# First full DLRM tower kernel: embedding gather, pairwise bilinear products in split float32r, and a three-layer top MLP pipelined across tiles in raw Bass

A Trainium2 kernel in raw Bass, reviewed for correctness before it was run.

## The reference

~~~python
import numpy as np
import jax
import jax.numpy as jnp
def _softmax(x, axis=-1):
    return jax.nn.softmax(x, axis=axis)
def _gelu(x):
    return jax.nn.gelu(x, approximate=True)
def _silu(x):
    return jax.nn.silu(x)
def _sigmoid(x):
    return jax.nn.sigmoid(x)
def _layernorm(x, axis=-1, eps=1e-05):
    m = jnp.mean(x, axis=axis, keepdims=True)
    v = jnp.var(x, axis=axis, keepdims=True)
    return (x - m) / jnp.sqrt(v + eps)
def _scatter_add(tgt, idx, src, axis=0):
    return tgt.at[idx].add(src)
def _segment_sum(src, seg, n):
    return jax.ops.segment_sum(src, seg, n)
kernel_name = 'mk_dlrm_tower_d1_rec_r8_52ee7f'
def setup_inputs(seed: int=0):
    np.random.seed(seed)
    _w = jnp.asarray
    def _rec_inputs():
        import jax
        import jax.numpy as jnp
        _tk = jax.random.key(seed)
        dense_ctx = jax.random.normal(jax.random.fold_in(_tk, 190), (2048, 16), jnp.float32)
        ids = jnp.stack([jax.random.randint(jax.random.fold_in(_tk, 200 + f), (2048,), 0, v, jnp.int32) for f, v in enumerate([1000, 1000, 1250, 1250, 12500, 1000, 125000, 125000, 1000, 125000, 1000, 125000, 1250, 125000, 1250, 125000, 1000, 1000, 125000, 12500, 12500, 1250, 1000, 1250, 1250, 1250, 1250, 1250, 12500, 12500, 1250, 1000, 1250, 1000, 1000, 12500, 1000, 1000, 1000, 1250])], axis=1)
        tbl_0 = 0.05 * jax.random.normal(jax.random.fold_in(_tk, 500 + 0), (1000, 32), jnp.float32)
        tbl_1 = 0.05 * jax.random.normal(jax.random.fold_in(_tk, 500 + 1), (1000, 32), jnp.float32)
        tbl_2 = 0.05 * jax.random.normal(jax.random.fold_in(_tk, 500 + 2), (1250, 32), jnp.float32)
        tbl_3 = 0.05 * jax.random.normal(jax.random.fold_in(_tk, 500 + 3), (1250, 32), jnp.float32)
        tbl_4 = 0.05 * jax.random.normal(jax.random.fold_in(_tk, 500 + 4), (12500, 32), jnp.float32)
        tbl_5 = 0.05 * jax.random.normal(jax.random.fold_in(_tk, 500 + 5), (1000, 32), jnp.float32)
        tbl_6 = 0.05 * jax.random.normal(jax.random.fold_in(_tk, 500 + 6), (125000, 32), jnp.float32)
        tbl_7 = 0.05 * jax.random.normal(jax.random.fold_in(_tk, 500 + 7), (125000, 32), jnp.float32)
        tbl_8 = 0.05 * jax.random.normal(jax.random.fold_in(_tk, 500 + 8), (1000, 32), jnp.float32)
        tbl_9 = 0.05 * jax.random.normal(jax.random.fold_in(_tk, 500 + 9), (125000, 32), jnp.float32)
        tbl_10 = 0.05 * jax.random.normal(jax.random.fold_in(_tk, 500 + 10), (1000, 32), jnp.float32)
        tbl_11 = 0.05 * jax.random.normal(jax.random.fold_in(_tk, 500 + 11), (125000, 32), jnp.float32)
        tbl_12 = 0.05 * jax.random.normal(jax.random.fold_in(_tk, 500 + 12), (1250, 32), jnp.float32)
        tbl_13 = 0.05 * jax.random.normal(jax.random.fold_in(_tk, 500 + 13), (125000, 32), jnp.float32)
        tbl_14 = 0.05 * jax.random.normal(jax.random.fold_in(_tk, 500 + 14), (1250, 32), jnp.float32)
        tbl_15 = 0.05 * jax.random.normal(jax.random.fold_in(_tk, 500 + 15), (125000, 32), jnp.float32)
        tbl_16 = 0.05 * jax.random.normal(jax.random.fold_in(_tk, 500 + 16), (1000, 32), jnp.float32)
        tbl_17 = 0.05 * jax.random.normal(jax.random.fold_in(_tk, 500 + 17), (1000, 32), jnp.float32)
        tbl_18 = 0.05 * jax.random.normal(jax.random.fold_in(_tk, 500 + 18), (125000, 32), jnp.float32)
        tbl_19 = 0.05 * jax.random.normal(jax.random.fold_in(_tk, 500 + 19), (12500, 32), jnp.float32)
        tbl_20 = 0.05 * jax.random.normal(jax.random.fold_in(_tk, 500 + 20), (12500, 32), jnp.float32)
        tbl_21 = 0.05 * jax.random.normal(jax.random.fold_in(_tk, 500 + 21), (1250, 32), jnp.float32)
        tbl_22 = 0.05 * jax.random.normal(jax.random.fold_in(_tk, 500 + 22), (1000, 32), jnp.float32)
        tbl_23 = 0.05 * jax.random.normal(jax.random.fold_in(_tk, 500 + 23), (1250, 32), jnp.float32)
        tbl_24 = 0.05 * jax.random.normal(jax.random.fold_in(_tk, 500 + 24), (1250, 32), jnp.float32)
        tbl_25 = 0.05 * jax.random.normal(jax.random.fold_in(_tk, 500 + 25), (1250, 32), jnp.float32)
        tbl_26 = 0.05 * jax.random.normal(jax.random.fold_in(_tk, 500 + 26), (1250, 32), jnp.float32)
        tbl_27 = 0.05 * jax.random.normal(jax.random.fold_in(_tk, 500 + 27), (1250, 32), jnp.float32)
        tbl_28 = 0.05 * jax.random.normal(jax.random.fold_in(_tk, 500 + 28), (12500, 32), jnp.float32)
        tbl_29 = 0.05 * jax.random.normal(jax.random.fold_in(_tk, 500 + 29), (12500, 32), jnp.float32)
        tbl_30 = 0.05 * jax.random.normal(jax.random.fold_in(_tk, 500 + 30), (1250, 32), jnp.float32)
        tbl_31 = 0.05 * jax.random.normal(jax.random.fold_in(_tk, 500 + 31), (1000, 32), jnp.float32)
        tbl_32 = 0.05 * jax.random.normal(jax.random.fold_in(_tk, 500 + 32), (1250, 32), jnp.float32)
        tbl_33 = 0.05 * jax.random.normal(jax.random.fold_in(_tk, 500 + 33), (1000, 32), jnp.float32)
        tbl_34 = 0.05 * jax.random.normal(jax.random.fold_in(_tk, 500 + 34), (1000, 32), jnp.float32)
        tbl_35 = 0.05 * jax.random.normal(jax.random.fold_in(_tk, 500 + 35), (12500, 32), jnp.float32)
        tbl_36 = 0.05 * jax.random.normal(jax.random.fold_in(_tk, 500 + 36), (1000, 32), jnp.float32)
        tbl_37 = 0.05 * jax.random.normal(jax.random.fold_in(_tk, 500 + 37), (1000, 32), jnp.float32)
        tbl_38 = 0.05 * jax.random.normal(jax.random.fold_in(_tk, 500 + 38), (1000, 32), jnp.float32)
        tbl_39 = 0.05 * jax.random.normal(jax.random.fold_in(_tk, 500 + 39), (1250, 32), jnp.float32)
        _rk = jax.random.fold_in(_tk, 7)
        W_top1 = 0.0354441 * jax.random.normal(jax.random.fold_in(_tk, 801), (796, 512), jnp.float32)
        W_top2 = 0.0441942 * jax.random.normal(jax.random.fold_in(_tk, 802), (512, 256), jnp.float32)
        W_top3 = 0.0625 * jax.random.normal(jax.random.fold_in(_tk, 803), (256, 1), jnp.float32)
        b_top1 = jnp.zeros((512,), jnp.float32)
        b_top2 = jnp.zeros((256,), jnp.float32)
        return (dense_ctx, ids, tbl_0, tbl_1, tbl_2, tbl_3, tbl_4, tbl_5, tbl_6, tbl_7, tbl_8, tbl_9, tbl_10, tbl_11, tbl_12, tbl_13, tbl_14, tbl_15, tbl_16, tbl_17, tbl_18, tbl_19, tbl_20, tbl_21, tbl_22, tbl_23, tbl_24, tbl_25, tbl_26, tbl_27, tbl_28, tbl_29, tbl_30, tbl_31, tbl_32, tbl_33, tbl_34, tbl_35, tbl_36, tbl_37, tbl_38, tbl_39, W_top1, b_top1, W_top2, b_top2, W_top3)
    dense_ctx, ids, tbl_0, tbl_1, tbl_2, tbl_3, tbl_4, tbl_5, tbl_6, tbl_7, tbl_8, tbl_9, tbl_10, tbl_11, tbl_12, tbl_13, tbl_14, tbl_15, tbl_16, tbl_17, tbl_18, tbl_19, tbl_20, tbl_21, tbl_22, tbl_23, tbl_24, tbl_25, tbl_26, tbl_27, tbl_28, tbl_29, tbl_30, tbl_31, tbl_32, tbl_33, tbl_34, tbl_35, tbl_36, tbl_37, tbl_38, tbl_39, W_top1, b_top1, W_top2, b_top2, W_top3 = _rec_inputs()
    def _L0_rec_setup():
        import itertools
        import jax, jax.numpy as jnp
        import numpy as np
        B, F, D = (512, 40, 32)
        P = F * (F - 1) // 2
        def _pair_indices(num_fields):
            pairs = np.array(list(itertools.combinations(range(num_fields), 2)), dtype=np.int32)
            return (pairs[:, 0], pairs[:, 1])
        key = jax.random.key(seed)
        k1, k2 = jax.random.split(key)
        x = jax.random.normal(k1, (B, F, D), dtype=jnp.float32)
        W = jax.random.normal(k2, (P, D, D), dtype=jnp.float32) * 0.05
        return {'x': x, 'W': W}
    _L0_rec_all = _L0_rec_setup()
    _L0_rec_in = {k: v for k, v in _L0_rec_all.items() if k in ('W',)}
    del _L0_rec_all
    return {'dense_ctx': dense_ctx, 'ids': ids, 'tbl_0': tbl_0, 'tbl_1': tbl_1, 'tbl_2': tbl_2, 'tbl_3': tbl_3, 'tbl_4': tbl_4, 'tbl_5': tbl_5, 'tbl_6': tbl_6, 'tbl_7': tbl_7, 'tbl_8': tbl_8, 'tbl_9': tbl_9, 'tbl_10': tbl_10, 'tbl_11': tbl_11, 'tbl_12': tbl_12, 'tbl_13': tbl_13, 'tbl_14': tbl_14, 'tbl_15': tbl_15, 'tbl_16': tbl_16, 'tbl_17': tbl_17, 'tbl_18': tbl_18, 'tbl_19': tbl_19, 'tbl_20': tbl_20, 'tbl_21': tbl_21, 'tbl_22': tbl_22, 'tbl_23': tbl_23, 'tbl_24': tbl_24, 'tbl_25': tbl_25, 'tbl_26': tbl_26, 'tbl_27': tbl_27, 'tbl_28': tbl_28, 'tbl_29': tbl_29, 'tbl_30': tbl_30, 'tbl_31': tbl_31, 'tbl_32': tbl_32, 'tbl_33': tbl_33, 'tbl_34': tbl_34, 'tbl_35': tbl_35, 'tbl_36': tbl_36, 'tbl_37': tbl_37, 'tbl_38': tbl_38, 'tbl_39': tbl_39, 'W_top1': W_top1, 'b_top1': b_top1, 'W_top2': W_top2, 'b_top2': b_top2, 'W_top3': W_top3, 'L0_rec_W': _L0_rec_in['W']}
def reference(dense_ctx, ids, tbl_0, tbl_1, tbl_2, tbl_3, tbl_4, tbl_5, tbl_6, tbl_7, tbl_8, tbl_9, tbl_10, tbl_11, tbl_12, tbl_13, tbl_14, tbl_15, tbl_16, tbl_17, tbl_18, tbl_19, tbl_20, tbl_21, tbl_22, tbl_23, tbl_24, tbl_25, tbl_26, tbl_27, tbl_28, tbl_29, tbl_30, tbl_31, tbl_32, tbl_33, tbl_34, tbl_35, tbl_36, tbl_37, tbl_38, tbl_39, W_top1, b_top1, W_top2, b_top2, W_top3, L0_rec_W):
    import jax
    import jax.numpy as jnp
    def _L0_rec_ref(x, W):
        import itertools
        import jax, jax.numpy as jnp
        import numpy as np
        B, F, D = (512, 40, 32)
        P = F * (F - 1) // 2
        def _pair_indices(num_fields):
            pairs = np.array(list(itertools.combinations(range(num_fields), 2)), dtype=np.int32)
            return (pairs[:, 0], pairs[:, 1])
        fi, fj = _pair_indices(x.shape[1])
        S = W + jnp.swapaxes(W, 1, 2)
        xi = x[:, fi, :]
        xj = x[:, fj, :]
        out = jnp.einsum('bpd,pde,bpe->bp', xi, S, xj)
        return out
    e = jnp.stack([tbl_0[ids[:, 0]], tbl_1[ids[:, 1]], tbl_2[ids[:, 2]], tbl_3[ids[:, 3]], tbl_4[ids[:, 4]], tbl_5[ids[:, 5]], tbl_6[ids[:, 6]], tbl_7[ids[:, 7]], tbl_8[ids[:, 8]], tbl_9[ids[:, 9]], tbl_10[ids[:, 10]], tbl_11[ids[:, 11]], tbl_12[ids[:, 12]], tbl_13[ids[:, 13]], tbl_14[ids[:, 14]], tbl_15[ids[:, 15]], tbl_16[ids[:, 16]], tbl_17[ids[:, 17]], tbl_18[ids[:, 18]], tbl_19[ids[:, 19]], tbl_20[ids[:, 20]], tbl_21[ids[:, 21]], tbl_22[ids[:, 22]], tbl_23[ids[:, 23]], tbl_24[ids[:, 24]], tbl_25[ids[:, 25]], tbl_26[ids[:, 26]], tbl_27[ids[:, 27]], tbl_28[ids[:, 28]], tbl_29[ids[:, 29]], tbl_30[ids[:, 30]], tbl_31[ids[:, 31]], tbl_32[ids[:, 32]], tbl_33[ids[:, 33]], tbl_34[ids[:, 34]], tbl_35[ids[:, 35]], tbl_36[ids[:, 36]], tbl_37[ids[:, 37]], tbl_38[ids[:, 38]], tbl_39[ids[:, 39]]], axis=1)
    z = _L0_rec_ref(e, L0_rec_W)
    z = z.reshape(z.shape[0], -1)
    h = jnp.concatenate([z, dense_ctx], axis=1)
    h = jnp.maximum(h @ W_top1 + b_top1, 0.0)
    h = jnp.maximum(h @ W_top2 + b_top2, 0.0)
    y = h @ W_top3
    return y
_drawn_inputs = setup_inputs
def setup_inputs(seed=0):
    import zlib
    import numpy as np
    out = dict(_drawn_inputs(seed))
    spreads = {'b_top1': (0.0, 0.1), 'b_top2': (0.0, 0.1)}
    factors = {'tbl_0': 8.0,
     'tbl_1': 8.0,
     'tbl_2': 8.0,
     'tbl_3': 7.435,
     'tbl_4': 7.811,
     'tbl_5': 7.666,
     'tbl_6': 8.0,
     'tbl_7': 7.752,
     'tbl_8': 7.629,
     'tbl_9': 7.367,
     'tbl_10': 7.732,
     'tbl_11': 8.0,
     'tbl_12': 7.426,
     'tbl_13': 7.823,
     'tbl_14': 7.858,
     'tbl_15': 8.0,
     'tbl_16': 8.0,
     'tbl_17': 7.489,
     'tbl_18': 8.0,
     'tbl_19': 8.0,
     'tbl_20': 7.614,
     'tbl_21': 8.0,
     'tbl_22': 7.884,
     'tbl_23': 7.144,
     'tbl_24': 8.0,
     'tbl_25': 8.0,
     'tbl_26': 7.58,
     'tbl_27': 8.0,
     'tbl_28': 7.849,
     'tbl_29': 7.954,
     'tbl_30': 7.918,
     'tbl_31': 7.133,
     'tbl_32': 8.0,
     'tbl_33': 7.99,
     'tbl_34': 7.835,
     'tbl_35': 7.559,
     'tbl_36': 8.0,
     'tbl_37': 8.0,
     'tbl_38': 8.0,
     'tbl_39': 7.747}
    for name, (base, spread) in spreads.items():
        noise = np.random.default_rng([zlib.crc32(name.encode()), seed]).standard_normal(out[name].shape)
        drawn = base * np.exp(spread * noise) if base else spread * noise
        out[name] = jnp.asarray(drawn.astype(out[name].dtype))
    for name, factor in factors.items():
        out[name] = (out[name] * factor).astype(out[name].dtype)
    return out
~~~

## The kernel

A first version; none has passed the check yet.

The kernel symmetrises the 780 pair matrices once, splits them into high and low float32r parts and keeps them stacked on 128 partitions, so one matmul contracts all four hi/lo cross terms. For each 128-row tile it gathers 40 embeddings, splits them on ScalarE and VectorE, transposes them on TensorE, multiplies by the stacked matrices, and multiplies the result by the partner field on VectorE. The sum over the embedding dimension is shared between a VectorE reduction and accumulating identity matmuls, which also transpose z. The top MLP of the previous tile runs in the gaps of the current tile, and two tiles are unrolled per loop trip.

~~~python
import concourse.bass as bass
from concourse import mybir
from contextlib import ExitStack
F32 = mybir.dt.float32
F32R = mybir.dt.float32r
I32 = mybir.dt.int32
ALU = mybir.AluOpType
ACT = mybir.ActivationFunctionType
AX = mybir.AxisListType
def dlrm_tower_program(nc, ids, tables, pair_w, dense_t, w1, b1, w2, b2, w3, out):
    BATCH, FIELDS = ids.shape
    PAIRS, DIM, _ = pair_w.shape
    B = 128
    TILES = BATCH // B
    NDENSE = dense_t.shape[0]
    H1, H2 = w1.shape[1], w2.shape[1]
    M1, M2 = H1 // 128, H2 // 128
    row_start = [0]
    for i in range(FIELDS - 1):
        row_start.append(row_start[-1] + FIELDS - 1 - i)
    CH = 32
    BANK = 16
    CHUNKS = -(-PAIRS // CH)
    GRP = 128
    CPG = GRP // CH
    FULL = PAIRS // GRP
    REST = PAIRS - FULL * GRP
    GROUPS = FULL + 1
    E_DVE = 15
    SUMS = DIM - E_DVE + 1
    UNIT = 8
    UNITS = FIELDS // UNIT
    BATCHF = 4
    BATCHES = FIELDS // BATCHF
    def pieces(lo, hi, cut):
        at = lo
        while at < hi:
            i = max(r for r in range(FIELDS - 1) if row_start[r] <= at)
            end = min(hi, row_start[i + 1], (at // cut + 1) * cut)
            yield i, at, end
            at = end
    def chunk(c):
        return c * CH, min((c + 1) * CH, PAIRS)
    UNIT_SLOT = [0, 2, 6, 10, 14]
    BATCH_SLOT = [0, 1, 4, 5, 8, 9, 12, 13, 16, 17]
    TOP1_SLOT = 5
    TOP2_SLOT = 20
    TOP3_SLOT = 24
    part_len = [SUMS // 4 + (k < SUMS % 4) for k in range(4)]
    part_at = [sum(part_len[:k]) for k in range(5)]
    K1 = FULL + 1
    top1_steps = [(m, k) for m in range(M1) for k in range(K1)]
    top2_steps = [(m, k) for m in range(M2) for k in range(M1)]
    QUARTERS = 128 // DIM
    QP = PAIRS // QUARTERS
    PIECE = 39
    NPIECE = QP // PIECE
    PC = PIECE * DIM
    with ExitStack() as ctx:
        def sb(name, shape, dt=F32):
            return ctx.enter_context(nc.sbuf_tensor(name, shape, dt))
        def ps(name, shape):
            return ctx.enter_context(nc.psum_tensor(name, shape, F32))
        def sem(name):
            return ctx.enter_context(nc.semaphore(name))
        s_stack = sb("s_stack", [128, PAIRS * DIM], F32R)
        products = sb("products", [128, 2, GRP * DIM])
        products_rest = sb("products_rest", [128, REST * DIM])
        x_rows = [sb(f"x_rows{h}", [128, FIELDS * DIM]) for h in range(2)]
        x_split = sb("x_split", [128, 2, UNIT, 4, DIM], F32R)
        x_stack = sb("x_stack", [128, FIELDS, B], F32R)
        ids_sb = [sb(f"ids_sb{h}", [128, FIELDS], I32) for h in range(2)]
        partial = sb("partial", [128, 2, GRP])
        partial_rest = sb("partial_rest", [128, REST])
        z_t = sb("z_t", [128, 2, K1, B])
        h1_t = sb("h1_t", [128, M1, B])
        h2_t = sb("h2_t", [128, M2, B])
        y_row = sb("y_row", [1, 2, B])
        w1_sb = sb("w1_sb", [128, K1, H1])
        w2_sb = sb("w2_sb", [128, M1, H2])
        w3_sb = sb("w3_sb", [128, M2])
        b1_sb = sb("b1_sb", [128, M1])
        b2_sb = sb("b2_sb", [128, M2])
        ident = sb("ident", [128, 128])
        ident_r = sb("ident_r", [128, 128], F32R)
        room = products[:, :, :].rearrange("p a n -> p (a n)")
        w_in = [room[:, k * PC:(k + 1) * PC] for k in range(2)]
        s_sum = room[:, 2 * PC:3 * PC]
        s_hi = [room[:, (3 + k) * PC:(4 + k) * PC].bitcast(F32R) for k in range(2)]
        s_lo = room[:, 5 * PC:6 * PC].bitcast(F32R)
        prod_ps = [ps(f"prod_ps{k}", [128, CH * DIM]) for k in range(2)]
        xt_ps = ps("xt_ps", [128, BATCHF, B])
        z_ps = [ps(f"z_ps{k}", [128, 4, B]) for k in range(2)]
        top_ps = ps("top_ps", [128, 4, B])
        ids_loaded = [sem(f"ids_loaded{h}") for h in range(2)]
        x_gathered = [sem(f"x_gathered{h}") for h in range(2)]
        dense_loaded = [sem(f"dense_loaded{h}") for h in range(2)]
        w_loaded = [sem(f"w_loaded{k}") for k in range(2)]
        w_turned = sem("w_turned")
        s_summed = sem("s_summed")
        s_hi_made = sem("s_hi_made")
        s_lo_made = sem("s_lo_made")
        s_placed = sem("s_placed")
        s_placed_hi = [sem(f"s_placed_hi{k}") for k in range(2)]
        gathers_begun = sem("gathers_begun")
        ids_begun = sem("ids_begun")
        weights_loaded = sem("weights_loaded")
        ident_made = sem("ident_made")
        ident_r_made = sem("ident_r_made")
        hi_made = sem("hi_made")
        lo_made = sem("lo_made")
        split_made = sem("split_made")
        xt_made = sem("xt_made")
        x_stacked = sem("x_stacked")
        t_made = sem("t_made")
        multiplied = sem("multiplied")
        part_summed = sem("part_summed")
        z_summed = sem("z_summed")
        z_stored = sem("z_stored")
        l1_summed = sem("l1_summed")
        h1_stored = sem("h1_stored")
        l2_summed = sem("l2_summed")
        h2_stored = sem("h2_stored")
        y_summed = sem("y_summed")
        y_stored = sem("y_stored")
        y_written = [sem(f"y_written{h}") for h in range(2)]
        def after(it, h, per_tile, n):
            return it * (2 * per_tile) + (h * per_tile + n)
        def wait(engine, semaphore, value):
            if not isinstance(value, int) or value > 0:
                engine.wait_ge(semaphore, value)
        block = ctx.enter_context(nc.Block())
        @block.sync
        def _(sp):
            def place_lo(sp, k):
                sp.wait_ge(s_lo_made, k + 1)
                for q in range(QUARTERS):
                    at = (q * QP + k * PIECE) * DIM
                    for r in (2, 3):
                        sp.dma_start(s_stack[r * DIM:(r + 1) * DIM, at:at + PC].bitcast(F32),
                                     s_lo[q * DIM:(q + 1) * DIM, :].bitcast(F32)).then_inc(s_placed, 16)
            for h in range(2):
                sp.dma_start(ids_sb[h][:, :], ids[h * B:(h + 1) * B, :]).then_inc(ids_loaded[h], 16)
            w_view = pair_w.rearrange("(q p) d e -> q d p e", q=QUARTERS)
            for k in range(NPIECE):
                if k >= 2:
                    sp.wait_ge(s_summed, k - 1)
                for q in range(QUARTERS):
                    sp.dma_start(
                        w_in[k % 2][q * DIM:(q + 1) * DIM, :].rearrange("d (p e) -> d p e", e=DIM),
                        w_view[q, :, k * PIECE:(k + 1) * PIECE, :]).then_inc(w_loaded[k % 2], 16)
                if k >= 1:
                    place_lo(sp, k - 1)
            place_lo(sp, NPIECE - 1)
            def tile(it, h):
                row = it * (2 * B) + h * B
                if not isinstance(it, int):
                    row = sp.snap(row)
                    sp.wait_ge(x_gathered[h], it * (16 * FIELDS))
                    sp.sem_inc(ids_begun, 1)
                    sp.dma_start(ids_sb[h][:, :], ids[bass.ds(row, B), :]).then_inc(ids_loaded[h], 16)
                if not isinstance(it, int):
                    sp.wait_ge(l1_summed, after(it, h, M1, -M1))
                    sp.sem_inc(ids_begun, 1)
                sp.dma_start(z_t[REST:REST + NDENSE, h, FULL, :],
                             dense_t[:, bass.ds(row, B)]).then_inc(dense_loaded[h], 16)
            tile(0, 0)
            tile(0, 1)
            with sp.Fori(1, TILES // 2) as it:
                tile(it, 0)
                tile(it, 1)
        @block.gpsimd
        def _(pool):
            nc.gpsimd.memset(ident[:, :], 1.0).then_inc(ident_made, 1)
            pool.wait_ge(ident_made, 1)
            nc.gpsimd.affine_select(out=ident[:, :], in_=ident[:, :], compare_op=ALU.is_equal, fill=0.0,
                                    base=0, pattern=[[1, 128]], channel_multiplier=-1).then_inc(ident_made, 1)
            def tile(it, h):
                wait(pool, multiplied, after(it, h, CHUNKS, -CHUNKS))
                pool.wait_ge(ids_loaded[h], (it + 1) * 16)
                pool.sem_inc(gathers_begun, 1)
                for f in range(FIELDS):
                    pool.indirect_dma_start(
                        x_rows[h][:, f * DIM:(f + 1) * DIM], None, tables[f],
                        bass.IndirectOffsetOnAxis(ap=ids_sb[h][:, f:f + 1], axis=0)).then_inc(x_gathered[h], 16)
            tile(0, 0)
            tile(0, 1)
            with pool.Fori(1, TILES // 2) as it:
                tile(it, 0)
                tile(it, 1)
        @block.scalar
        def _(act):
            act.dma_start(w1_sb[:, 0:FULL, :],
                          w1[0:FULL * GRP, :].rearrange("(k p) n -> p k n", p=128)).then_inc(weights_loaded, 16)
            act.dma_start(w1_sb[0:REST + NDENSE, FULL, :], w1[FULL * GRP:, :]).then_inc(weights_loaded, 16)
            act.dma_start(w2_sb[:, :, :], w2.rearrange("(k p) n -> p k n", p=128)).then_inc(weights_loaded, 16)
            act.dma_start(w3_sb[:, :], w3[:, :]).then_inc(weights_loaded, 16)
            act.dma_start(b1_sb[:, :], b1[:, :]).then_inc(weights_loaded, 16)
            act.dma_start(b2_sb[:, :], b2[:, :]).then_inc(weights_loaded, 16)
            act.wait_ge(ident_made, 2)
            nc.scalar.activation(ident_r[:, :], ident[:, :], ACT.Copy).then_inc(ident_r_made, 1)
            for k in range(NPIECE):
                act.wait_ge(s_summed, k + 1)
                if k >= 2:
                    act.wait_ge(s_placed_hi[k % 2], (k // 2) * 16 * 2 * QUARTERS)
                    act.wait_ge(s_lo_made, k - 1)
                nc.scalar.activation(s_hi[k % 2], s_sum, ACT.Copy).then_inc(s_hi_made, 1)
                act.wait_ge(s_hi_made, k + 1)
                for q in range(QUARTERS):
                    at = (q * QP + k * PIECE) * DIM
                    for r in (0, 1):
                        act.dma_start(s_stack[r * DIM:(r + 1) * DIM, at:at + PC].bitcast(F32),
                                      s_hi[k % 2][q * DIM:(q + 1) * DIM, :].bitcast(F32)).then_inc(s_placed_hi[k % 2], 16)
            def field_view(h, u):
                return x_rows[h][:, u * UNIT * DIM:(u + 1) * UNIT * DIM].rearrange("p (f d) -> p f d", d=DIM)
            def split_unit(it, h, u):
                s = (UNITS * h + u) % 2
                if u == 0:
                    act.wait_ge(x_gathered[h], (it + 1) * (16 * FIELDS))
                wait(act, xt_made, after(it, h, BATCHES, 2 * (u - 1)))
                nc.scalar.activation(x_split[:, s, :, 0::2, :],
                                     field_view(h, u).unsqueeze(2).to_broadcast([128, UNIT, 2, DIM]),
                                     ACT.Copy).then_inc(hi_made, 1)
                act.wait_ge(lo_made, after(it, h, UNITS, u + 1))
                nc.scalar.activation(x_split[:, s, :, 3, :], x_split[:, s, :, 1, :],
                                     ACT.Copy).then_inc(split_made, 1)
            def stack_batch(it, h, b):
                act.wait_ge(xt_made, after(it, h, BATCHES, b + 1))
                nc.scalar.activation(x_stack[:, b * BATCHF:(b + 1) * BATCHF, :], xt_ps[:, :, :],
                                     ACT.Copy).then_inc(x_stacked, 1)
            def store_z(it, h, g):
                act.wait_ge(z_summed, after(it, h, GROUPS, g + 1))
                if g == 0:
                    wait(act, l1_summed, after(it, h, M1, -M1))
                if g < FULL:
                    nc.scalar.activation(z_t[:, h, g, :], z_ps[g % 2][:, 0, :], ACT.Copy).then_inc(z_stored, 1)
                else:
                    nc.scalar.activation(z_t[0:REST, h, g, :], z_ps[FULL % 2][0:REST, 0, :], ACT.Copy).then_inc(z_stored, 1)
            def store_h1(it, h, m):
                act.wait_ge(l1_summed, after(it, h, M1, M1))
                nc.scalar.activation(h1_t[:, m, :], top_ps[:, m, :], ACT.Relu,
                                     bias=b1_sb[:, m:m + 1]).then_inc(h1_stored, 1)
            def store_h2(it, h, m):
                act.wait_ge(l2_summed, after(it, h, M2, M2))
                nc.scalar.activation(h2_t[:, m, :], top_ps[:, m, :], ACT.Relu,
                                     bias=b2_sb[:, m:m + 1]).then_inc(h2_stored, 1)
            def store_y(it, h, row):
                act.wait_ge(y_summed, after(it, h, 1, 1))
                wait(act, y_written[h], it * 16)
                nc.scalar.activation(y_row[0:1, h, :], top_ps[0:1, 2, :], ACT.Copy).then_inc(y_stored, 1)
                act.wait_ge(y_stored, after(it, h, 1, 1))
                act.dma_start(out[bass.ds(row, B), :].rearrange("b o -> o b"),
                              y_row[0:1, h, :]).then_inc(y_written[h], 16)
            top1_end = TOP1_SLOT + (K1 * M1 - 1) // 2
            top2_end = TOP2_SLOT + (M1 * M2 - 1) // 2
            def tile(it, h, before):
                for s in range(CHUNKS):
                    if s in UNIT_SLOT:
                        split_unit(it, h, UNIT_SLOT.index(s))
                    if s in BATCH_SLOT:
                        stack_batch(it, h, BATCH_SLOT.index(s))
                    if before and s == 3:
                        store_z(*before[:2], FULL - 1)
                        store_z(*before[:2], FULL)
                    if s >= 8 and s % 4 == 0:
                        store_z(it, h, s // 4 - 2)
                    if before:
                        if s == top1_end:
                            act.wait_ge(weights_loaded, 16 * 6)
                            for m in range(M1):
                                store_h1(*before[:2], m)
                        if s == top2_end:
                            for m in range(M2):
                                store_h2(*before[:2], m)
                        if s == TOP3_SLOT:
                            store_y(*before)
            tile(0, 0, None)
            tile(0, 1, (0, 0, 0))
            with act.Fori(1, TILES // 2) as it:
                tile(it, 0, (it - 1, 1, it * (2 * B) - B))
                tile(it, 1, (it, 0, it * (2 * B)))
            last = TILES // 2 - 1
            store_z(last, 1, FULL - 1)
            store_z(last, 1, FULL)
            for m in range(M1):
                store_h1(last, 1, m)
            for m in range(M2):
                store_h2(last, 1, m)
            store_y(last, 1, BATCH - B)
            for h in range(2):
                act.wait_ge(y_written[h], 16 * (TILES // 2))
        @block.vector
        def _(dve):
            for k in range(NPIECE):
                dve.wait_ge(w_loaded[k % 2], 16 * QUARTERS * (k // 2 + 1))
                if k >= 1:
                    dve.wait_ge(s_hi_made, k)
                    dve.wait_ge(s_lo_made, k)
                nc.vector.transpose(s_sum, w_in[k % 2]).then_inc(w_turned, 1)
                dve.wait_ge(w_turned, k + 1)
                nc.vector.tensor_tensor(s_sum, s_sum, w_in[k % 2], ALU.add).then_inc(s_summed, 1)
                dve.wait_ge(s_summed, k + 1)
                dve.wait_ge(s_hi_made, k + 1)
                if k >= 1:
                    dve.wait_ge(s_placed, k * 16 * 2 * QUARTERS)
                nc.vector.tensor_tensor(s_lo, s_sum, s_hi[k % 2].bitcast(F32), ALU.subtract).then_inc(s_lo_made, 1)
            def low_part(it, h, u):
                s = (UNITS * h + u) % 2
                if u == 0:
                    dve.wait_ge(x_gathered[h], (it + 1) * (16 * FIELDS))
                dve.wait_ge(hi_made, after(it, h, UNITS, u + 1))
                nc.vector.tensor_tensor(
                    x_split[:, s, :, 1, :],
                    x_rows[h][:, u * UNIT * DIM:(u + 1) * UNIT * DIM].rearrange("p (f d) -> p f d", d=DIM),
                    x_split[:, s, :, 0, :].bitcast(F32), ALU.subtract).then_inc(lo_made, 1)
            def multiply(it, h, c):
                lo, hi = chunk(c)
                g = c // CPG
                if c % CPG == 0 and g < FULL:
                    wait(dve, z_summed, after(it, h, GROUPS, g - 1 if g >= 2 else g - 2))
                if g == FULL:
                    wait(dve, z_summed, after(it, h, GROUPS, 0))
                dve.wait_ge(t_made, after(it, h, CHUNKS, c + 1))
                for i, a, b in pieces(lo, hi, CH):
                    j = i + 1 + a - row_start[i]
                    if g < FULL:
                        at = (a - g * GRP) * DIM
                        dst = products[:, g % 2, at:at + (b - a) * DIM]
                    else:
                        dst = products_rest[:, (a - lo) * DIM:(b - lo) * DIM]
                    last = nc.vector.tensor_tensor(
                        dst, prod_ps[(CHUNKS * h + c) % 2][:, (a - lo) * DIM:(b - lo) * DIM],
                        x_rows[h][:, j * DIM:(j + b - a) * DIM], ALU.mult)
                last.then_inc(multiplied, 1)
            def sum_part(it, h, g):
                dve.wait_ge(multiplied, after(it, h, CHUNKS, min(CPG * (g + 1), CHUNKS)))
                if g < FULL:
                    wait(dve, z_summed, after(it, h, GROUPS, g - 1 if g >= 2 else g - 2))
                    nc.vector.tensor_reduce(
                        partial[:, g % 2, :],
                        products[:, g % 2, :].rearrange("p (n e) -> p n e", e=DIM)[:, :, 0:E_DVE],
                        AX.X, ALU.add).then_inc(part_summed, 1)
                else:
                    nc.vector.tensor_reduce(
                        partial_rest[:, :], products_rest[:, :].rearrange("p (n e) -> p n e", e=DIM),
                        AX.X, ALU.add).then_inc(part_summed, 1)
            def tile(it, h, before):
                low_part(it, h, 0)
                if before:
                    sum_part(*before, FULL - 1)
                    sum_part(*before, FULL)
                for c in range(CHUNKS):
                    multiply(it, h, c)
                    if c in UNIT_SLOT[1:]:
                        low_part(it, h, UNIT_SLOT.index(c))
                    if c >= CPG and c % CPG == 0 and c // CPG <= FULL - 1:
                        sum_part(it, h, c // CPG - 1)
            tile(0, 0, None)
            tile(0, 1, (0, 0))
            with dve.Fori(1, TILES // 2) as it:
                tile(it, 0, (it - 1, 1))
                tile(it, 1, (it, 0))
            sum_part(TILES // 2 - 1, 1, FULL - 1)
            sum_part(TILES // 2 - 1, 1, FULL)
        @block.tensor
        def _(pe):
            def turn_batch(it, h, b):
                u = b * BATCHF // UNIT
                s = (UNITS * h + u) % 2
                pe.wait_ge(split_made, after(it, h, UNITS, u + 1))
                wait(pe, x_stacked, after(it, h, BATCHES, b))
                for k in range(BATCHF):
                    f = (b * BATCHF + k) % UNIT
                    last = nc.tensor.matmul(xt_ps[:, k, :],
                                            x_split[:, s, f, :, :].rearrange("p r d -> p (r d)"),
                                            ident_r[:, :], start=True, stop=True)
                last.then_inc(xt_made, 1)
            def row_products(it, h, c):
                lo, hi = chunk(c)
                wait(pe, multiplied, after(it, h, CHUNKS, c - 1))
                waited = -1
                for i, a, b in pieces(lo, hi, BANK):
                    if i // BATCHF > waited:
                        waited = i // BATCHF
                        pe.wait_ge(x_stacked, after(it, h, BATCHES, waited + 1))
                    last = nc.tensor.matmul(
                        prod_ps[(CHUNKS * h + c) % 2][:, (a - lo) * DIM:(b - lo) * DIM],
                        x_stack[:, i, :], s_stack[:, a * DIM:b * DIM], start=True, stop=True)
                last.then_inc(t_made, 1)
            def sum_group(it, h, g, part):
                if part == 0:
                    pe.wait_ge(multiplied, after(it, h, CHUNKS, CPG * (g + 1)))
                    wait(pe, z_stored, after(it, h, GROUPS, g - 1 if g >= 2 else -g))
                p = products[:, g % 2, :].rearrange("p (n e) -> p n e", e=DIM)
                for n in range(part_at[part], part_at[part + 1]):
                    if n < SUMS - 1:
                        lhs = p[:, :, E_DVE + n]
                    else:
                        pe.wait_ge(part_summed, after(it, h, GROUPS, g + 1))
                        lhs = partial[:, g % 2, :]
                    last = nc.tensor.matmul(z_ps[g % 2][:, 0, :], lhs, ident[:, :],
                                            start=(n == 0), stop=(n == SUMS - 1))
                if part == 3:
                    last.then_inc(z_summed, 1)
            def sum_rest(it, h):
                pe.wait_ge(part_summed, after(it, h, GROUPS, GROUPS))
                pe.wait_ge(z_stored, after(it, h, GROUPS, FULL - 1))
                nc.tensor.matmul(z_ps[FULL % 2][0:REST, 0, :], partial_rest[:, :], ident[:, :],
                                 start=True, stop=True).then_inc(z_summed, 1)
            def layer1(it, h, step):
                m, k = top1_steps[step]
                if step == 0:
                    pe.wait_ge(weights_loaded, 16 * 6)
                    pe.wait_ge(dense_loaded[h], (it + 1) * 16)
                    pe.wait_ge(z_stored, after(it, h, GROUPS, GROUPS))
                    wait(pe, y_stored, after(it, h, 1, 0))
                rows = 128 if k < FULL else REST + NDENSE
                last = nc.tensor.matmul(top_ps[:, m, :], w1_sb[0:rows, k, m * 128:(m + 1) * 128],
                                        z_t[0:rows, h, k, :], start=(k == 0), stop=(k == K1 - 1))
                if k == K1 - 1:
                    last.then_inc(l1_summed, 1)
            def layer2(it, h, step):
                m, k = top2_steps[step]
                if step == 0:
                    pe.wait_ge(h1_stored, after(it, h, M1, M1))
                last = nc.tensor.matmul(top_ps[:, m, :], w2_sb[:, k, m * 128:(m + 1) * 128],
                                        h1_t[:, k, :], start=(k == 0), stop=(k == M1 - 1))
                if k == M1 - 1:
                    last.then_inc(l2_summed, 1)
            def layer3(it, h):
                pe.wait_ge(h2_stored, after(it, h, M2, M2))
                for k in range(M2):
                    last = nc.tensor.matmul(top_ps[0:1, 2, :], w3_sb[:, k:k + 1], h2_t[:, k, :],
                                            start=(k == 0), stop=(k == M2 - 1))
                last.then_inc(y_summed, 1)
            def tile(it, h, before):
                for s in range(CHUNKS):
                    if s in BATCH_SLOT:
                        turn_batch(it, h, BATCH_SLOT.index(s))
                    row_products(it, h, s)
                    if before and s < 4:
                        sum_group(*before, FULL - 1, s)
                    if before and s == 3:
                        sum_rest(*before)
                    if s >= 5:
                        sum_group(it, h, (s - 5) // 4, (s - 5) % 4)
                    if before:
                        for n in range(2 * (s - TOP1_SLOT), 2 * (s - TOP1_SLOT) + 2):
                            if 0 <= n < len(top1_steps):
                                layer1(*before, n)
                        for n in range(2 * (s - TOP2_SLOT), 2 * (s - TOP2_SLOT) + 2):
                            if 0 <= n < len(top2_steps):
                                layer2(*before, n)
                        if s == TOP3_SLOT:
                            layer3(*before)
            pe.wait_ge(ident_made, 2)
            pe.wait_ge(ident_r_made, 1)
            pe.wait_ge(s_placed, NPIECE * 16 * 2 * QUARTERS)
            pe.wait_ge(s_placed_hi[0], -(-NPIECE // 2) * 16 * 2 * QUARTERS)
            pe.wait_ge(s_placed_hi[1], (NPIECE // 2) * 16 * 2 * QUARTERS)
            tile(0, 0, None)
            tile(0, 1, (0, 0))
            with pe.Fori(1, TILES // 2) as it:
                tile(it, 0, (it - 1, 1))
                tile(it, 1, (it, 0))
            last_tile = (TILES // 2 - 1, 1)
            for part in range(4):
                sum_group(*last_tile, FULL - 1, part)
            sum_rest(*last_tile)
            for n in range(len(top1_steps)):
                layer1(*last_tile, n)
            for n in range(len(top2_steps)):
                layer2(*last_tile, n)
            layer3(*last_tile)
N_TABLES = 40
def kernel(**inputs):
    import numpy as _np
    import concourse.bacc as _bacc
    from concourse import mybir as _mybir
    from concourse.bass_utils import run_bass_kernel_spmd as _run
    nc = _bacc.Bacc("TRN2", target_bir_lowering=False, num_devices=1)
    arrays = {}
    def dram(name, a):
        a = _np.ascontiguousarray(a)
        arrays[name] = a
        return nc.dram_tensor(name, a.shape, _mybir.dt.from_np(a.dtype), kind="ExternalInput").ap()
    ids = dram("ids_dram", inputs["ids"])
    tables = [dram(f"tbl_{f}_dram", inputs[f"tbl_{f}"]) for f in range(N_TABLES)]
    pair_w = dram("pair_w_dram", inputs["L0_rec_W"])
    dense_t = dram("dense_t_dram", _np.asarray(inputs["dense_ctx"]).T)
    w1, w2 = (dram(f"{n}_dram", inputs[n]) for n in ("W_top1", "W_top2"))
    b1, b2, w3 = (dram(f"{n}_dram", _np.asarray(inputs[n]).reshape(-1, 128).T)
                  for n in ("b_top1", "b_top2", "W_top3"))
    out = nc.dram_tensor("out_0_dram", (ids.shape[0], 1), _mybir.dt.float32, kind="ExternalOutput").ap()
    dlrm_tower_program(nc, ids, tables, pair_w, dense_t, w1, b1, w2, b2, w3, out)
    r = _run(nc, [arrays], core_ids=[0])
    return r.results[0]["out_0_dram"]
~~~

## The check

The check is the build for the chip, then a run in the instruction-level simulator with its race detector on. The run must end, and the outputs must be finite and agree with the reference within bounds. The ways it can end:

A. it passes
B. a data race: two accesses to the same memory (SBUF, PSUM or DRAM) that nothing orders, a PSUM bank conflict among them
C. a semaphore race: a wait that different increments can meet, or an increment or clear that is not ordered with a wait and can change what the wait sees
D. deadlock or hang: instructions wait on each other for ever, whether the build finds the cycle, the simulator stops, or the run times out
E. NaN or inf turns up in an output or on the way
F. wrong values: finite, but they differ from the reference by more than the check allows
G. a read of memory that was never written or still holds another tile's data, or an access out of bounds
H. the build refuses the kernel: no space, an operand or instruction that the hardware rules do not allow, or a check of the builder such as low-precision accumulation
I. the chip stops the program with an error

## The review, before the run

Write T = 2·it + h. `after(it, h, n, x)` is then n·T + x, so all the counts become linear in the tile number.

**Space.** SBUF adds up to about 205,200 bytes per partition: `s_stack` 99,840, `products` 32,768, `x_stack` 20,480, `w1_sb` 14,336, and the rest. The Trainium skill (SBUF page) gives roughly 208 KiB usable, so this fits with little to spare. PSUM is 2+2+1+1+1+1 = 8 banks. The setup views in `room` end at 6·1248 = 7488 of 8192.

**Setup.**
- `w_in` is reloaded after `s_summed >= k-1`, when the add of piece k-2 has finished.
- `s_sum` is overwritten after `s_hi_made >= k` and `s_lo_made >= k`.
- `s_lo` is reused after `s_placed >= 128k`, with exactly 8 DMAs per piece.
- `s_hi` parity waits are 128·(k//2). TensorE waits for 640, 384 and 256 in total, which match 5, 3 and 2 pieces.
- The first `multiply` overwrites `room` only after `t_made`, which follows those waits.

**x path.**
- `x_split` slot U%2 is rewritten after `xt_made >= 10T+2(u-1)`, which is exactly unit U-2. VectorE's low part inherits that through `hi_made`.
- `x_stack` has one buffer. ScalarE overwrites batch b only after `xt_made >= 10T+b+1`, from a TensorE instruction issued after all of tile T-1's `row_products`. That is safe through in-order matmul completion.
- `x_rows[h]` is regathered after `multiplied >= 25(T-1)`. ScalarE's reads are covered through `hi_made`, then `low_part`, then `multiplied`.
- `ids_sb[h]` is reloaded after `x_gathered >= 640·it`.

**Products and z.**
- `prod_ps` parity (25h+c)%2 equals global chunk parity, and the wait 25T+c-1 covers chunk c-2.
- `products` and `partial` wait for group g-2. For g = 0 and 1 the values 7T-2 and 7T-1 name groups 4 and 5 of the previous tile, the correct slot owners.
- `z_ps` waits 7T+g-1, 7T and 7T-1 are right. `sum_rest` waits for group 4, the last user of bank 0.
- `products_rest` and `partial_rest` are protected by `z_summed >= 7T` at chunk 24.
- One accumulation group is open per bank at a time in `z_ps` and `top_ps`.

**Top layers.** Each `top_ps` read waits for all matmuls of its layer, and the next layer waits for all stores. This leaves no ScalarE/TensorE bank overlap. The dense DMA and `store_z` wait for `l1_summed >= 4(T-1)`, which is tile T-2. `y_written` reaches 128 for each h.

**Deadlock.** The slots were walked in order.
- ScalarE slot 2 needs `low_part(1)`, which follows chunk 2 and needs only TensorE slot 2.
- ScalarE slot 3 needs TensorE slot 3, whose `part_summed` comes from VectorE's tile prologue.
- TensorE slot 5 needs ScalarE slot 3.
- Fields 4, 8, 12, …, 36 are first needed in chunks 4, 8, 12, 15, 18, 20, 22, 23 and 24, always later than their batch slots.

No cycle was found, and the epilogue orders match across engines.

**Shared DMA semaphores.** `x_gathered`, `w_loaded` and `s_placed` are waited on only at full totals, and the next batch is issued behind a consumer of that wait.

**Indices and numerics.** `row_start` has 40 entries and ends at 780. `part_at` is 0, 5, 10, 14, 18, so e = 15..31 plus the partial are each counted once. The r order of `x_split` (hi, lo, hi, lo) against `s_stack` (hi, hi, lo, lo) gives all four cross terms. The last `w1` block uses 28 rows, all written. The VectorE block transpose gives each pair's own transpose, because each pair's matrix is one 32×32 block.

**Least trusted place.** `s_stack` is read by float32r matmuls but is filled by DMAs through `.bitcast(F32)` on both sides. The DMA page of the Trainium skill says a float32r destination always counts as a cast, which HWDGE cannot do, so the bitcast is needed. The bits were already rounded by ScalarE and VectorE. A builder that demands a rounding producer for each float32r operand could still refuse it. Register-valued waits and the snapped row index are a smaller build risk.

Chances: A 57, B 8, C 3, D 4, E 1, F 4, G 3, H 19, I 1.

Forecast: A

## The result

The version passed the check.

## Why

The version passed the build, the simulator and the race detector. Below, T is the tile number 2·it + h. `after(it, h, n, x)` is then n·T + x, so each count is linear across the two peeled tiles and the seven loop trips. The slips named here were not run.

**Product banks.** `row_products` waits on `after(it, h, CHUNKS, c - 1)`. With G = 25T + c, a count of G − 1 means VectorE has finished chunk G − 2, the previous user of `prod_ps[(CHUNKS * h + c) % 2]`. With `c - 2`, TensorE could write banks that VectorE is still reading.

**Products.** For g ≥ 2, `multiply` waits for `z_summed` at 7T + g − 1, which is group g − 2 complete. This wait is needed. In slot 8 TensorE issues `row_products(8)` first and part 3 of group 0 after it, so `t_made` for chunk 8 does not cover those reads. With `g - 2`, chunk 8 could overwrite `products` slot 0 under them. For g = 0 and 1 TensorE's program order also covers the reuse, because the older group's matmuls precede the row products.

**Tile seam.** Group 5 and the rest of tile T − 1 are summed in slots 0 to 3 of tile T. On VectorE, `sum_part(*before, FULL - 1)` stands before the chunk loop, and `multiply` of chunk 4, which waits for `z_summed` at 7T − 1, stands after it. TensorE reaches that count in slot 3, and what it needs from VectorE for it (that `sum_part`, the first low part and chunks 0 and 1) all stands before chunk 4. If `sum_part` stood after the chunk loop, chunk 4 would be the earlier instruction and wait for TensorE, while TensorE waited for the `sum_part` behind chunk 4: a deadlock.

**Gathered rows.** The gather waits for `multiplied` at 25(T − 1), so tile T − 2 has finished with `x_rows[h]`. Its ScalarE reads are covered through `hi_made`, `low_part` and `multiplied`. With `-2 * CHUNKS` the gather could land under the last chunks of tile T − 2.

**The single `x_stack`.** `stack_batch` waits for `xt_made`, set by a matmul that follows every row product of tile T − 1 on TensorE. The Trainium skill (TensorE page) states that matmuls complete in program order. Later batches are stacked before their fields are needed: field 4 starts at pair 150, in chunk 4, and its batch is in slot 1.

**Setup views in `products`.** VectorE's first product waits for `t_made`. TensorE issues no row product before the placement totals 640, 384 and 256, which are 5, 3 and 2 pieces of eight DMAs at 16 each. Without the two `s_placed_hi` waits, products could overwrite `s_hi` while DMAs read it, and matmuls could read unplaced `s_stack`.

**DMA counts.** `x_gathered[h]` is waited on only at multiples of 640. The next gathers need ids that SP loads after its own wait on the previous total, so no later increment can fill an earlier wait. `w_loaded` and `s_placed` follow the same pattern.

**Values.** The hi, lo, hi, lo rows of `x_split` meet the hi, hi, lo, lo rows of `s_stack`, so all four cross terms enter. The part bounds 0, 5, 10, 14, 18 count e = 15 to 31 and the VectorE partial once each.

The pass also shows that the build accepts DMA through `.bitcast(F32)` views into the float32r `s_stack`. It does not show the size of the numerical error or how near it lies to the bound, nor which waits are redundant, since no run leaves one out.

## On a chip

The simulator pass leaves open how the chip rounds float32r in the hi/lo split and whether the four-term sum keeps its accuracy there; nothing shown settles that. Overlap of two engines in one PSUM bank and quadrant would end with an error on the chip, as the Trainium skill (PSUM page) states; by the code, the `multiplied`, `x_stacked`, `z_stored`, `h1_stored`, `h2_stored` and `y_stored` waits on TensorE, with the readers' waits on its own counts, keep engines apart, but no chip run is shown.

## The review in hindsight

The forecast was right. The deciding step was turning `after` into n·T + x and checking each buffer's wait against the exact previous user, the g = 0 and 1 cases that reach back into the previous tile included. The slot walk across the three engines then found no cycle, and the run ended.

The least trusted place, the float32r `s_stack` filled through F32 views, was a fair doubt: nothing printed proves that the builder accepts it, and the run settled it.

One real gap remains. The numerics paragraph shows that every cross term is present but puts no size on the remaining error and sets none against the check's bound. A smaller one is that the review treats all waits alike. It does not separate those that TensorE's program order already covers, such as `products` for g = 0 and 1, from those that stand alone, such as g ≥ 2, where a slip would show.

## What to carry to other kernels

In a pipeline that carries one tile's tail into the next, rewrite every semaphore value as a linear count in the tile number and check that it covers the last use of the slot by each engine that touches it, directly or through a chain of other waits, the wrapped cases included. Then walk the engines' program orders slot by slot over the seam. For DMAs that share a semaphore, confirm that waits ask only for full totals and that the next batch cannot start until the waiter, or another wait on the same total that the next batch stands behind, has passed: the Trainium skill (DMA page) notes that a later DMA's early completions can otherwise fill the count.
